# A change to a kernel

A Trainium2 kernel in raw Bass. Each change is traced through the code before it is run; then its result is given, and at the end why.

## The inputs

The reference program's inputs, by name, type and shape:

~~~text
L0_attn_x: float32 [8, 512, 128]
L0_attn_wq1: float32 [64, 64]
L0_attn_bq1: float32 [64]
L0_attn_wk1: float32 [64, 64]
L0_attn_bk1: float32 [64]
L0_attn_wv1: float32 [64, 64]
L0_attn_bv1: float32 [64]
L0_attn_wo1: float32 [64, 64]
L0_attn_bo1: float32 [64]
L0_attn_wq2: float32 [64, 64]
L0_attn_bq2: float32 [64]
L0_attn_wk2: float32 [64, 64]
L0_attn_bk2: float32 [64]
L0_attn_wv2: float32 [64, 64]
L0_attn_bv2: float32 [64]
L0_attn_wo2: float32 [64, 64]
L0_attn_bo2: float32 [64]
L0_attn_g1: float32 [64]
L0_attn_be1: float32 [64]
L0_attn_g2: float32 [64]
L0_attn_be2: float32 [64]
L0_attn_w_ff1: float32 [512, 128]
L0_attn_b_ff1: float32 [512]
L0_attn_w_ff2: float32 [128, 512]
L0_attn_b_ff2: float32 [128]
L0_attn_g_ff: float32 [128]
L0_attn_be_ff: float32 [128]
L0_ffn_Wg: float32 [128, 16]
L0_ffn_w1: float32 [16, 128, 512]
L0_ffn_w2: float32 [16, 512, 128]
L1_attn_Wq: float32 [128, 128]
L1_attn_Wk: float32 [128, 128]
L1_attn_Wv: float32 [128, 128]
L1_attn_Wo: float32 [128, 128]
L1_ffn_gate_w: float32 [8, 128]
L1_ffn_gate_b: float32 [8]
L1_ffn_w0: float32 [8, 256, 128]
L1_ffn_b0: float32 [8, 256]
L1_ffn_w1: float32 [8, 256, 128]
L1_ffn_b1: float32 [8, 256]
L1_ffn_w2: float32 [8, 128, 256]
L1_ffn_b2: float32 [8, 128]
~~~

## The kernel

This version passes the check below. Parts that the changes do not touch are left out, as marked.

~~~python
import math
from contextlib import ExitStack
import numpy as np
import concourse.bass as bass
from concourse import mybir
F32, BF16 = mybir.dt.float32, mybir.dt.bfloat16
U32, I32 = mybir.dt.uint32, mybir.dt.int32
ALU = mybir.AluOpType
ACT = mybir.ActivationFunctionType
AX = mybir.AxisListType
P = 128
NB, S, D = 8, 512, 128
QT = S // P
NT = NB * QT
HD, H = 8, 16
HALF = D // 2
NG = H // 2
# ... lines 18 to 25 left out
MASK = -1.0e30
BIG = 3.0e38
E0, F0 = 16, 512
CAP = NB * S // E0
FC0 = F0 // P
E1, F1, TOP = 8, 256, 2
# ... lines 32 to 83 left out
    order = [2 * g + j for j in range(2) for g in range(NG)]
    return (slopes[order][:, None] * (np.arange(S) - S // 2)[None, :].astype(np.float32)).astype(np.float32)
class Tally:
    def __init__(self, adds):
        self.adds, self.n = adds, {}
    def at(self, name):
        return self.n.get(name, 0)
    def step(self, step):
        for name, k in self.adds(step).items():
            self.n[name] = self.n.get(name, 0) + k
def wait(eng, sem, value):
    if value > 0:
# ... lines 96 to 102 stand in the diff
BANKS, RING, MAX_BANK, SUM_BANK, MISC_BANK = 8, 3, 3, 6, 7
MISC = {
    0: {0: [("zTa", 2)], 1: [("ln3a", -2), ("zT", 2)], 2: [("norm", -1, QT - 1)], 3: [("ln3b", -2), ("shift", 0, 1)], 4: [("q", 2)],
# ... lines 106 to 124 stand in the diff
        (quad, kt), c = divmod(i // 4, QT), i % 4
        return c % 2, False, [(2 * quad + c // 2, kt, 0, S, 0)]
    quad, e = divmod(i, 10)
    slot, j = 2 * quad + e % 4 // 2, e % 2
    if e < 4:
        return j, True, [(slot, t, P * t, P * (t + 1), P * t) for t in range(QT)]
# ... lines 131 to 133 left out
def max_unit(i, layer):
    half, r = divmod(i, UNITS[layer] // 2)
# ... lines 136 to 139 left out
    j, first = 1 - e % 2, QT * half + 2 * quad
# ... lines 141 to 152 left out
def plan(b):
    def live(d):
        return 0 <= b + d < STREAM
    def layer(d):
        return min(b + d, STREAM - 1) // NB
    steps = []
    def add(name, d, arg=0):
# ... lines 160 to 167 stand in the diff
                        add(*step)
        for step in EXTRA.get(b, {}).get(place, []):
            add(*step)
    def fetch(d, half):
        add("fetch", d, (half, NB <= b + d < NB + 2))
    def total(d, group, late):
        add("sum", d, (group, late))
# ... lines 175 to 190 left out
        for at in sorted(late):
            total(*late[at], 0)
    place = 0
# ... lines 194 to 214 left out
def adds(step):
    name, d, arg, layer = step
    both = {"misc": 1, "misc_free": 1}
# ... lines 218 to 221 left out
    table = {
        "load": {"z_in": 16}, "loadx": {"x_in": 16}, "sum": {"summed": 1}, "take": {"taken": 1},
        "norm": {**both, "dve": 1}, "zTa": {}, "zT": both,
        "q": {**both, "split": 1, "pool": 3, "q_out": 16 * PARTS}, "k": {**both, "split": 1, "pool": 3, "k_out": 16 * PARTS},
        "v": both, "z": both, "shift": {**both, "shift_in": 64}, "minus": {"dve": 1 + layer, "minus": 1},
        "onT": both, "yT": both, "ff1": both, "x2T": both, "logits": both,
        "proj": {**both, "dve": 1, "moments": 1, "rstd": 1, "pool": 1} if layer == 0 else both,
# ... lines 229 to 238 stand in the diff
    for b in range(-3, STREAM + 1):
        yield b, plan(b)
def columns(buf):
    at = [0]
    def take(n):
        at[0] += n
        return buf[:, at[0] - n:at[0]]
    return take
def attention(nc, const, psum, banks, strips, late, work, dram, weights, routes, out, experts_of):
    with ExitStack() as ctx:
        def sb(name, shape, dt=F32):
            return ctx.enter_context(nc.sbuf_tensor(f"a_{name}", shape, dt))
        sems = {k: ctx.enter_context(nc.semaphore(f"a_{k}")) for k in (
            "z_in", "x_in", "scores", "probs", "summed", "taken", "misc", "misc_free", "split",
            "q_out", "k_out", "strips0", "strips1", "max_in", "max_out", "minus", "shift_in", "moments", "rstd",
            "y", "yb", "s", "rows", "gate_in", "gate_tanh", "gate_out",
            "x2", "x2_out", "xn2", "xn2_out", "dve", "pool")}
        ps_sum, ps_misc = banks[:, SUM_BANK, :], banks[:, MISC_BANK, :]
        q_strip, k_strip, v_aug = strips["q"], strips["k"], strips["v"]
        probs = [sb(f"probs{i}", [P, 4, S]) for i in range(2)]
        probs_c = sb("probs_c", [P, 4, S // 2])
        z_in, z_T = sb("z_in", [P, QT, D]), [sb(f"z_T{i}", [P, S]) for i in range(2)]
# ... lines 261 to 275 stand in the diff
        z_both = others[TOP:]
        take = columns(work)
        x_in, x2, s0_out, xn2, y3, y, yb, t0, t1, t2 = (take(S).rearrange("p (t d) -> p t d", t=QT) for _ in range(10))
        y_T, xn2_T, hid = take(S), take(S), take(FC0 * S).rearrange("p (c n) -> p c n", c=FC0)
        s1_out = resid
        norms = {k: (sb(f"{k}_stats", [P, n, 6]), sb(f"{k}_moments", [P, n, 2]), sb(f"{k}_veps", [P, n]), sb(f"{k}_rstd", [P, n]))
                 for k, n in (("proj", 2 * QT), ("ff2", QT), ("ln3a", QT))}
# ... lines 283 to 294 left out
        (experts0_sems, experts0), (experts1_sems, experts1) = experts_of(ctx, probs)
        routed = ((experts0_sems["placed"], experts0_sems["weighed"]), (experts1_sems["slots"], experts1_sems["weighed"]))
        with nc.Block() as block:
            @block.sync
            def _(sp):
                n = Tally(adds)
                for b, steps in batches():
# ... lines 302 to 305 left out
                    for step in steps:
                        name, d, arg, layer = step
                        at = b + d - NB * layer
                        par = (b + d) % 2
                        if name == "load":
                            wait(sp, sems["misc"], n.at("misc"))
                            if layer == 1:
                                wait(sp, sems["xn2_out"], 16 * (at + 1))
                            sp.dma_start(z_in[:], z_src[layer][at]).then_inc(sems["z_in"], 16)
                        if name == "loadx":
                            if layer == 1:
                                wait(sp, sems["x2_out"], 16 * (at + 1))
                            sp.dma_start(x_in[:], x_src[layer][at]).then_inc(sems["x_in"], 16)
                        if name in ("q", "k"):
                            wait(sp, sems["strips1"], n.at("strips1"))
                            wait(sp, sems["split"], n.at("split") + 1)
                            order = (0, 0, 0, 1, 1, 2) if name == "q" else (0, 1, 2, 0, 1, 0)
                            for a in range(PARTS):
                                sp.dma_start(dram[name][par][:, a, :, :],
                                             parts[name][:, order[a], :]).then_inc(sems[f"{name}_out"], 16)
                        if name == "fetch":
                            half, first = arg
# ... lines 328 to 332 left out
                            for j in range(2):
                                for k, strip in (("q", q_strip), ("k", k_strip)):
                                    sp.dma_start(strip[par][STRIP * j:STRIP * j + ROW_ALIBI, slots, :],
                                                 dram[k][par][HD * j:HD * (j + 1), :, slots, :].rearrange("r a g n -> (r a) g n")
                                                 ).then_inc(sems[f"strips{half}"], 16)
                            if first:
                                for j in range(2):
                                    sp.dma_start(k_strip[par][STRIP * j + ROW_ALIBI:STRIP * j + ROW_SHIFT, slots, :],
                                                 dram["alibi"][NG * j + QT * half:NG * j + QT * (half + 1)].rearrange("g r n -> r g n")
                                                 ).then_inc(sems[f"strips{half}"], 16)
                        if name == "shift":
                            wait(sp, sems["misc_free"], n.at("misc_free") + 1)
                            for j in range(2):
                                for a in range(2):
# ... lines 347 to 356 stand in the diff
                            wait(sp, sems["xn2"], n.at("xn2") + 1)
                            sp.dma_start(xn_dst[at], xn2[:]).then_inc(sems["xn2_out"], 16)
                        n.step(step)
                wait(sp, sems["x2_out"], n.at("x2_out"))
                wait(sp, sems["xn2_out"], n.at("xn2_out"))
            @block.tensor
            def _(pe):
                n = Tally(adds)
                def claim():
                    wait(pe, sems["misc_free"], n.at("misc_free"))
                def rows(j, end):
                    return slice(STRIP * j, STRIP * j + end)
                for b, steps in batches():
# ... lines 370 to 372 left out
                    if b == 1 or b == MIX1:
                        wait(pe, sems["probs"], n.at("probs"))
                        wait(pe, sems["max_out"], n.at("max_out"))
                        claim()
                        (experts0 if b == 1 else experts1)["tiles_tensor"](pe)
                    for step in steps:
                        name, d, arg, layer = step
                        causal = layer == 1
                        par = (b + d) % 2
                        if name == "unit":
# ... lines 383 to 386 left out
                            half, jm, masked_m, max_pieces = max_unit(mi, max_layer) if mi is not None else (0, 1, False, [])
# ... lines 388 to 394 left out
                            def max_piece(i):
                                slot, qt, lo, hi, at = max_pieces[i]
# ... lines 397 to 407 left out
                            if mi is not None:
                                if mi % (UNITS[max_layer] // 2) == 0:
                                    wait(pe, sems[f"strips{half}"], n.at(f"strips{half}"))
                                wait(pe, sems["max_out"], n.at("max_out") - (RING - 1))
# ... lines 412 to 445 left out
                        if name == "norm":
# ... lines 447 to 450 left out
                            mm.then_inc(sems["misc"], 1)
# ... lines 452 to 456 left out
                        if name == "zT" and layer == 0:
# ... lines 458 to 461 left out
                            mm.then_inc(sems["misc"], 1)
                        if name == "zT" and layer == 1:
# ... lines 464 to 467 left out
                            mm.then_inc(sems["misc"], 1)
                        if name in ("q", "k"):
                            claim()
                            pe.matmul(ps_misc, w_of[layer][name][:], z_T[par][:], start=True, stop=True).then_inc(sems["misc"], 1)
                        if name in ("v", "z"):
# ... lines 473 to 476 left out
                            mm.then_inc(sems["misc"], 1)
                        if name == "shift":
                            wait(pe, sems["minus"], n.at("minus"))
                            claim()
                            for t in range(QT):
                                mm = pe.matmul(ps_misc[0:2 * NG, t * P:(t + 1) * P], minus[:, t, :], ident_bf[:], start=True, stop=True)
                            mm.then_inc(sems["misc"], 1)
                        if name == "onT":
                            claim()
# ... lines 486 to 492 stand in the diff
                            mm.then_inc(sems["misc"], 1)
                        if name == "yT":
                            wait(pe, sems["y"], n.at("y"))
                            claim()
                            for t in range(QT):
                                mm = pe.transpose(ps_misc[:, t * P:(t + 1) * P], y[:, t, :], ident[:])
                            mm.then_inc(sems["misc"], 1)
                        if name == "ff1":
                            claim()
                            pe.matmul(ps_misc, w_ff1[:, arg * P:(arg + 1) * P], y_T[:], start=True, stop=True).then_inc(sems["misc"], 1)
                        if name in ("ff2a", "ff2"):
# ... lines 504 to 508 left out
                            if name == "ff2":
                                mm.then_inc(sems["misc"], 1)
                        if name == "count":
                            claim()
                            experts1["route_tensor"](pe).then_inc(sems["misc"], 1)
                        if name == "x2T":
# ... lines 515 to 518 left out
                            mm.then_inc(sems["misc"], 1)
                        if name == "logits":
# ... lines 521 to 523 left out
                            mm.then_inc(sems["misc"], 1)
                        n.step(step)
            @block.scalar
            def _(act):
                n = Tally(adds)
                for b, steps in batches():
                    if b == -1:
                        experts0["route_scalar"](act)
                    if b == 1:
                        experts0["tiles_scalar"](act)
                    if b == MIX1:
# ... lines 535 to 540 stand in the diff
                            bank = banks[:, n.at("scores") % RING, :]
                            wait(act, sems["summed"], n.at("summed"))
                            wait(act, sems["scores"], n.at("scores") + 1)
                            e = si % 10
                            if layer == 0:
                                act.activation(probs[si // 4 % 2][:, si % 4, :], bank, ACT.Exp).then_inc(sems["probs"], 1)
                            elif e < 8:
                                act.activation(probs[e // 4][:, e % 4, :], bank, ACT.Exp).then_inc(sems["probs"], 1)
                            else:
                                act.activation(probs_c[:, e - 8:4:2, :], bank.rearrange("p (k n) -> p k n", k=2), ACT.Exp).then_inc(sems["probs"], 1)
                        if name == "take":
                            wait(act, sems["summed"], n.at("summed"))
                            act.activation(o_strip[arg % 2][:], ps_sum, ACT.Copy).then_inc(sems["taken"], 1)
                        if name in ("zT", "onT", "yT", "x2T"):
                            wait(act, sems["misc"], n.at("misc") + 1)
                            dst = {"zT": z_T[par], "onT": o_T, "yT": y_T, "x2T": xn2_T}[name]
                            act.activation(dst[:], ps_misc, ACT.Copy).then_inc(sems["misc_free"], 1)
                        if name == "shift":
                            wait(act, sems["misc"], n.at("misc") + 1)
                            wait(act, sems["shift_in"], n.at("shift_in"))
                            act.activation(shift[:], ps_misc[0:2 * NG, :], ACT.Copy).then_inc(sems["misc_free"], 1)
                        if name == "v":
                            wait(act, sems["misc"], n.at("misc") + 1)
                            wait(act, sems["summed"], n.at("summed"))
                            act.activation(v_aug[par][:, :, :, 0:HD], ps_misc.rearrange("p (t h v) -> p t h v", t=QT, h=H),
# ... lines 566 to 572 stand in the diff
                            wait(act, sems["misc"], n.at("misc") + 1)
# ... lines 574 to 585 stand in the diff
            def _(dve):
                n = Tally(adds)
                linked = [0]
                def link(op):
                    linked[0] += 1
                    op.then_inc(sems["dve"], 1)
                    wait(dve, sems["dve"], n.at("dve") + linked[0])
# ... lines 593 to 601 left out
                for b, steps in batches():
# ... lines 603 to 611 left out
                    for step in steps:
                        name, d, arg, layer = step
                        at = b + d - NB * layer
                        par = (b + d) % 2
                        linked[0] = 0
                        if name == "unit" and arg[1] is not None:
                            _, mi, max_layer = arg
                            bank = banks[:, MAX_BANK + n.at("max_in") % RING, :]
                            half, j, _, pieces = max_unit(mi, max_layer)
                            slot, qt, *_ = pieces[0]
# ... lines 622 to 648 stand in the diff
                            link(dve.reciprocal(o_den[:], v[:, :, :, HD]))
                            o = o_norm[par][:, :, 4 * HD * arg:4 * HD * (arg + 1)].rearrange("p t (c v) -> p t c v", c=4)
                            dve.tensor_tensor(o, v[:, :, :, 0:HD], o_den[:].unsqueeze(3).broadcast_to([P, QT, 4, HD]),
                                              ALU.mult).then_inc(sems["misc_free"], 1)
                        if name == "z":
                            wait(dve, sems["misc"], n.at("misc") + 1)
                            dve.tensor_tensor(resid[par][:], ps_misc.rearrange("p (t d) -> p t d", t=QT),
                                              bo[:].unsqueeze(1).broadcast_to([P, QT, D]), ALU.add).then_inc(sems["misc_free"], 1)
                        if name == "proj" and layer == 0:
                            wait(dve, sems["misc"], n.at("misc") + 1)
                            dve.tensor_tensor(y0[:], ps_misc.rearrange("p (t d) -> p t d", t=QT), resid[par][:],
                                              ALU.add).then_inc(sems["misc_free"], 1)
                            wait(dve, sems["misc_free"], n.at("misc_free") + 1)
                            moments_of("proj", y0, HALF, 2 * QT)
                        if name == "ff2":
                            wait(dve, sems["misc"], n.at("misc") + 1)
                            wait(dve, sems["yb"], n.at("yb"))
                            dve.tensor_tensor(t0[:], ps_misc.rearrange("p (t d) -> p t d", t=QT), yb[:],
                                              ALU.add).then_inc(sems["misc_free"], 1)
                            wait(dve, sems["misc_free"], n.at("misc_free") + 1)
# ... lines 669 to 683 stand in the diff
                        if name == "logits":
                            wait(dve, sems["misc"], n.at("misc") + 1)
                            dve.tensor_tensor(routes[1]["logits"][:, QT * at:QT * (at + 1), :], ps_misc[:, 0:QT * E1].rearrange("p (t e) -> p t e", t=QT),
                                              bg[:].unsqueeze(1).broadcast_to([P, QT, E1]), ALU.add).then_inc(sems["misc_free"], 1)
                        assert linked[0] == n.adds(step).get("dve", 0), (step, linked[0])
                        n.step(step)
            @block.gpsimd
            def _(pool):
                n = Tally(adds)
                linked = [0]
                def link(op):
                    linked[0] += 1
                    op.then_inc(sems["pool"], 1)
                    wait(pool, sems["pool"], n.at("pool") + linked[0])
# ... lines 698 to 704 left out
                for b, steps in batches():
# ... lines 706 to 709 left out
                    for step in steps:
                        name, d, arg, layer = step
# ... lines 712 to 715 left out
                        if name in ("q", "k"):
                            a, full, r = parts[name], whole[name], rest
                            wait(pool, sems[f"{name}_out"], n.at(f"{name}_out"))
                            wait(pool, sems["misc_free"], n.at("misc_free") + 1)
# ... lines 720 to 722 left out
                            pool.tensor_tensor(a[:, 2, :], r[:], a[:, 1, :], ALU.subtract).then_inc(sems["split"], 1)
                        if name in norms and layer == 0:
                            inverse_deviation(name)
                        if name == "ln1":
# ... lines 727 to 734 left out
                            pool.tensor_tensor(y[:], y3[:], bcast(be12), ALU.add).then_inc(sems["y"], 1)
                            wait(pool, sems["y"], n.at("y") + 1)
                            pool.tensor_tensor(yb[:], y[:], bcast(b_ff2), ALU.add).then_inc(sems["yb"], 1)
                        if name == "ln2":
# ... lines 739 to 744 left out
                            pool.tensor_tensor(s0_out[:], t2[:], bcast(be_ff), ALU.add).then_inc(sems["s"], 1)
# ... lines 746 to 752 left out
                        if name == "gather":
                            wait(pool, routed[layer][0], 1)
                            wait(pool, sems["gate_in"], n.at("gate_in"))
# ... lines 756 to 760 left out
                        if name == "gate":
# ... lines 762 to 765 left out
                            if layer == 0:
                                pool.tensor_tensor(z[:], rows[0][:], per(0), ALU.mult).then_inc(sems["gate_in"], 1)
                            else:
                                pool.tensor_tensor(z_both[0][:], rows[0][:], per(0), ALU.mult)
                                link(pool.tensor_tensor(z_both[1][:], rows[1][:], per(1), ALU.mult))
                                pool.tensor_tensor(z[:], z_both[0][:], z_both[1][:], ALU.add).then_inc(sems["gate_in"], 1)
# ... lines 772 to 785 stand in the diff
def first_best(dve, link, logits, experts, number, best, flag, first, onehot):
    def per(t):
        return t[:].unsqueeze(2).broadcast_to([P, NT, experts])
    numbers = number.unsqueeze(1).broadcast_to([P, NT, experts])
    link(dve.tensor_reduce(best[:], logits, AX.X, ALU.max))
    link(dve.tensor_tensor(flag[:], logits, per(best), ALU.is_ge))
    link(dve.tensor_tensor(flag[:], flag[:], numbers, ALU.mult))
    link(dve.tensor_reduce(first[:], flag[:], AX.X, ALU.min))
    link(dve.tensor_tensor(onehot[:], numbers, per(first), ALU.is_equal))
def places(dve, link, read, before, totals, run, pos):
    link(dve.tensor_copy(run[0][:], totals))
    a, b, k = 0, 1, 1
    while k < NT:
        dve.tensor_copy(run[b][:, 0:k, :], run[a][:, 0:k, :])
        link(dve.tensor_tensor(run[b][:, k:NT, :], run[a][:, k:NT, :], run[a][:, 0:NT - k, :], ALU.add))
        a, b, k = b, a, 2 * k
    link(dve.tensor_tensor(pos[:], run[a][:], totals, ALU.subtract))
    read(dve.tensor_tensor(pos[:], pos[:], before, ALU.add))
    return run[a]
def pipelined(eng, count, lead):
    first = 5
# ... lines 807 to 823 left out
def normalise0(nc, const, psum, strips, dram, w, tokens, logits, weights, loads):
    with ExitStack() as ctx:
        def sb(name, shape, dt=F32):
            return ctx.enter_context(nc.sbuf_tensor(f"n0_{name}", shape, dt))
        names = ("consts", "const", "moments", "rstd", "xn", "xn_out", "xT", "xnT", "scored", "zeroed0",
                 *(f"x_in{i}" for i in range(4)), "row_fill", "rows_out", "strips", "weights", "positions", "bv_wide", "bv_out", "dve", "pool")
        sems = {k: ctx.enter_context(nc.semaphore(f"n0_{k}")) for k in names}
# ... lines 831 to 837 left out
        pos, pos_rest, pos_parts = sb("pos", [H, S]), sb("pos_rest", [H, S]), sb("pos_parts", [H, 3, S], BF16)
# ... lines 839 to 843 left out
        with nc.Block() as block:
            @block.sync
            def _(sp):
                for i in range(LOADS):
                    sp.dma_start(x_all[:, i * PER:(i + 1) * PER, :], x_src[:, i * PER:(i + 1) * PER, :]).then_inc(sems[f"x_in{i}"], 16)
# ... lines 849 to 854 left out
                for i in range(2):
                    for j in range(2):
                        for k, rows, at, n in (("q", "ones", ROW_ALIBI, ROW_SHIFT - ROW_ALIBI), ("k", "zeros", ROW_ALIBI, ROW_SHIFT - ROW_ALIBI),
                                               ("k", "ones", ROW_SHIFT, ROW_END - ROW_SHIFT)):
                            sp.dma_start(strips[k][i][STRIP * j + at:STRIP * j + at + n, :, :],
                                         rows_of[rows][0:n * NG, :]).then_inc(sems["rows_out"], 16)
# ... lines 861 to 869 left out
            def _(pe):
# ... lines 871 to 885 left out
                pe.matmul(ps_scores[:, 1, 0:D], bv_wide[:], weights["by_layer"][0]["o"][:], start=True, stop=True).then_inc(sems["bv_out"], 1)
            @block.scalar
            def _(act):
                for b in range(NB):
# ... lines 890 to 892 left out
                    act.activation(xn_T[b % 2][:], ps_max[:, b % 2, :], ACT.Copy).then_inc(sems["xnT"], 1)
            @block.vector
            def _(dve):
                linked = [0]
                def link(op):
                    linked[0] += 1
                    op.then_inc(sems["dve"], 1)
                    dve.wait_ge(sems["dve"], linked[0])
                link(dve.memset(const["ones"][:], 1.0))
                dve.memset(const["minus_half"][:], -0.5).then_inc(sems["const"], 1)
                for i in range(LOADS):
                    at = slice(i * PER, (i + 1) * PER)
                    dve.wait_ge(sems[f"x_in{i}"], 16)
# ... lines 906 to 937 left out
            def _(pool):
# ... lines 939 to 941 left out
                half = const["minus_half"]
# ... lines 943 to 950 left out
SEND = ((0, 12), (12, 22), (22, NT))
def made_of(work):
    return work[:, WORK - 4 * CAP * D // P:WORK]
def experts0(nc, ctx, xn_all, work, scratch, logits, send_at, const, psum, dram, w, route):
    def sb(name, shape, dt=F32):
        return ctx.enter_context(nc.sbuf_tensor(f"m0_{name}", shape, dt))
# ... lines 957 to 959 left out
    sems = {k: ctx.enter_context(nc.semaphore(f"m0_{k}")) for k in names}
    ps_scores, ps_max, ps_sum, ps_misc = psum
# ... lines 962 to 974 left out
    best, first, loc, start, valid, slot, send = (take(NT) for _ in range(7))
# ... lines 976 to 981 left out
    def tiles_sync(sp):
# ... lines 983 to 987 left out
        def store(e, par):
# ... lines 989 to 992 left out
        sp.wait_ge(sems["sent"], 16 * NT)
# ... lines 994 to 1015 left out
    def tiles_tensor(pe):
# ... lines 1017 to 1025 left out
        for k, par, fixed in pipelined(pe, E0, 2):
            if fixed is None or fixed < E0:
                pe.wait_ge(sems[f"w_in{par}"], uses(k, par, 32) + 32)
                pe.wait_ge(sems["rowsT_out"], k + 1)
                for c in range(FC0):
                    bank, at = 2 * (par % 2) + c // 2, CAP * (c % 2)
# ... lines 1032 to 1057 left out
        for k, par, fixed in pipelined(act, E0, 2):
# ... lines 1059 to 1066 left out
    def route_vector(dve):
        linked = [0]
        def link(op):
            linked[0] += 1
            op.then_inc(sems["dve"], 1)
            dve.wait_ge(sems["dve"], linked[0])
        number = const["all"][:, C_EXP0:C_EXP0 + E0]
# ... lines 1074 to 1091 left out
        dve.tensor_copy(route["at"][0][:], slot[:]).then_inc(sems["placed"], 1)
# ... lines 1093 to 1100 left out
        for k, par, fixed in pipelined(dve, E0, 2):
# ... lines 1102 to 1117 left out
                                    xn_all[:, t, :], None).then_inc(sems["sent"], 16)
        if part == len(SEND) - 1:
            pool.wait_ge(sems["sent"], 16 * NT)
# ... lines 1121 to 1126 left out
def experts1(nc, ctx, xn_all, work, const, psum, dram, w, route):
    def sb(name, shape, dt=F32):
        return ctx.enter_context(nc.sbuf_tensor(f"m1_{name}", shape, dt))
# ... lines 1130 to 1132 left out
    sems = {k: ctx.enter_context(nc.semaphore(f"m1_{k}")) for k in names}
    ps_scores, ps_max, ps_sum, ps_misc = psum
    logits, weight, at = route["logits"], route["weight"], route["at"]
# ... lines 1136 to 1148 left out
    onehot = [take_early(NT * E1).rearrange(by_expert, e=E1) for i in range(TOP + 1)]
    best, first, slot = [take_early(NT) for i in range(2)], take_early(NT), take_early(NT)
# ... lines 1151 to 1154 left out
    sent = dram["sent1"].rearrange("(n t p) d -> n p t d", t=CT1, p=P)
# ... lines 1156 to 1165 left out
    def tiles_sync(sp):
# ... lines 1167 to 1171 left out
        def tokens(k, par):
            sp.dma_start(rows[par][:], one(sent, k)).then_inc(sems[f"rows_in{par}"], 16)
        def store(k, par):
# ... lines 1175 to 1178 left out
        sp.wait_ge(sems["sent"], 16 * NT * TOP)
# ... lines 1180 to 1210 left out
        for k, par, fixed in pipelined(pe, TILES1, 2):
# ... lines 1212 to 1235 left out
    def tiles_scalar(act):
        def rows_out(k, par):
            act.wait_ge(sems["rowsT"], k + 1)
            act.activation(rows_T[par][:], ps_max[:, 0, 0:SLOTS1], ACT.Copy).then_inc(sems["rowsT_out"], 1)
        for k in range(2):
            rows_out(k, k)
        for k, par, fixed in pipelined(act, TILES1, 2):
# ... lines 1243 to 1251 left out
            if fixed is None or fixed < TILES1 - 2:
                rows_out(k + 2, (par + 2) % 4)
    linked = [0]
    def linking(dve):
        def link(op):
            linked[0] += 1
# ... lines 1258 to 1268 stand in the diff
        dve.tensor_tensor(gap[:], best[1][:], best[0][:], ALU.subtract).then_inc(sems["gap"], 1)
    def place_vector(dve, read, value):
        link = linking(dve)
        def last_read(op):
# ... lines 1273 to 1279 stand in the diff
        link(dve.tensor_copy(ends[0][:], used[:]))
        a, b, k = 0, 1, 1
        while k < E1:
            dve.tensor_copy(ends[b][:, 0:k], ends[a][:, 0:k])
            link(dve.tensor_tensor(ends[b][:, k:E1], ends[a][:, k:E1], ends[a][:, 0:E1 - k], ALU.add))
            a, b, k = b, a, 2 * k
        link(dve.tensor_tensor(past[:], const["all"][0:1, C_TILE:C_TILE + TILES1].unsqueeze(2).broadcast_to([1, TILES1, E1]),
                               ends[a][0:1, :].unsqueeze(1).broadcast_to([1, TILES1, E1]), ALU.is_ge))
# ... lines 1288 to 1294 stand in the diff
            link(dve.tensor_tensor(flag[:], pos[:], onehot[i][:], ALU.mult))
            link(dve.tensor_reduce(slot[:], flag[:], AX.X, ALU.add))
            op = dve.tensor_copy(at[i][:], slot[:])
            if i == 0:
                link(op)
        op.then_inc(sems["slots"], 1)
    def weigh_vector(dve):
        dve.wait_ge(sems["gap_exp"], 1)
        dve.tensor_scalar(divisor[:], gap_exp[:], 1.0, 2.0, ALU.add, ALU.mult).then_inc(sems["weighed"], 1)
# ... lines 1304 to 1306 left out
        dve.tensor_tensor(weight[1][:], gap_exp[:], weight[0][:], ALU.mult).then_inc(sems["weighed"], 1)
    def tiles_vector(dve):
        for k, par, fixed in pipelined(dve, TILES1, 2):
# ... lines 1310 to 1316 left out
            if fixed != 0:
                last = (par + 3) % 4
                dve.wait_ge(sems["made"], k)
                if fixed is None or fixed > 4:
                    dve.wait_ge(sems[f"stored{last}"], uses(k - 1, last, 16))
                dve.tensor_tensor(made[last][:], made_bank[last % 2][:, 0:CT1 * D].rearrange("p (t d) -> p t d", t=CT1),
                                  pack[last][:, B2_AT:B2_AT + D].unsqueeze(1).broadcast_to([P, CT1, D]), ALU.add).then_inc(sems["made_out"], 1)
    def send_pool(pool, part):
# ... lines 1325 to 1340 stand in the diff
    with ExitStack() as ctx:
        def sb(name, shape, dt=F32):
            return ctx.enter_context(nc.sbuf_tensor(name, shape, dt))
        def ps(name, shape):
            return ctx.enter_context(nc.psum_tensor(name, shape, F32))
# ... lines 1346 to 1363 left out
        routes = [{"at": [sb(f"at{n}{i}", [P, NT], U32) for i in range(k)], "weight": [sb(f"weight{n}{i}", [P, NT]) for i in range(k)]}
                  for n, k in ((0, 1), (1, TOP))]
        work = sb("work", [P, WORK])
        logits0 = made_of(work)[:, 7 * NT:7 * NT + NT * E0].rearrange("p (t e) -> p t e", t=NT)
        routes[1]["logits"] = sb("logits1", [P, NT, E1])
# ... lines 1369 to 1383 left out
def layout(v):
    f = {k: np.asarray(a) for k, a in v.items()}
    order = np.arange(P).reshape(NG, 2, HD).transpose(1, 2, 0).reshape(P)
# ... lines 1387 to 1390 left out
    def both(name):
# ... lines 1392 to 1420 left out
~~~

## The check

Each version is built for the chip and then run in the instruction-level simulator with its race detector on. The run must end, and the outputs must be finite and agree with the reference within bounds. A version can fail by a data race, a semaphore race, a deadlock, NaN or inf, wrong values, a read of memory that it has not written, or a refusal by the build. The simulator fills memory that was never written with NaN and refuses most reads of bytes that still belong to an earlier tile.

## Change 1, to the kernel above

~~~diff
--- before.py
+++ after.py
@@ -96,7 +96,7 @@
         eng.wait_ge(sem, value)
 STREAM = 2 * NB
 ROUTE1 = NB + 1
-MIX1 = NB + 3
+MIX1 = NB + 4
 QUADS = H // 4
 UNITS = (H * QT, 10 * QUADS)
 PLACES = 32
@@ -106,19 +106,36 @@
         5: [("onT", -1)], 6: [("k", 2)], 7: [("proj", -1), ("gather", -1)], 8: [("v", 1), ("load", 3)], 9: [("ln1", -1), ("x2T", -2)],
         10: [("norm", 0, 0)], 11: [("logits", -2)], 12: [("z", 1)], 15: [("yT", -1)], 16: [("fetch", 2, 0), ("ff1", -1, 0)],
         17: [("ff1", -1, 1)], 18: [("norm", 0, 1)], 19: [("ff1", -1, 2)], 20: [("ff1", -1, 3)], 21: [("shift", 1, 0)],
-        22: [("gate", -1), ("ff2a", -1)], 23: [("ff2", -1)], 25: [("ln2", -1)], 26: [("norm", 0, 2)], 28: [("mix", -1)]},
+        22: [("gate", -1), ("ff2a", -1)], 23: [("ff2", -1)], 24: [("tanh", -1)], 25: [("ln2", -1)], 26: [("norm", 0, 2), ("gz", -1)], 28: [("mix", -1)],
+        30: [("store", -1)]},
     1: {0: [("zT", 2)], 2: [("shift", 0, 1)], 3: [("q", 2)], 4: [("norm", -1, QT - 1)], 5: [("k", 2)], 7: [("onT", -1)],
-        8: [("v", 1), ("load", 3)], 12: [("norm", 0, 0)], 16: [("fetch", 2, 0)], 17: [("proj", -1)], 19: [("shift", 1, 0)], 20: [("norm", 0, 1)],
+        8: [("v", 1), ("load", 3)], 10: [("proj", -1)], 12: [("norm", 0, 0)], 16: [("fetch", 2, 0)], 19: [("shift", 1, 0)], 20: [("norm", 0, 1)],
         28: [("norm", 0, 2)]},
 }
+LAST0 = {
+    **MISC[0], 7: [("proj", -1)], 11: [("gather", -1), ("logits", -2)], 15: [], 16: [("fetch", 2, 0)], 17: [("yT", -1)], 18: [("norm", 0, 1), ("ff1", -1, 0)],
+    19: [("ff1", -1, 1)], 20: [("ff1", -1, 2)], 21: [("shift", 1, 0), ("ff1", -1, 3)], 22: [("gate", -1)], 23: [("ff2a", -1)], 24: [("ff2", -1)], 25: [("tanh", -1), ("ln2", -1)],
+    26: [], 28: [("gz", -1)], 30: [("mix", -1)], 31: [("store", -1)],
+}
+def mixed(d, *at):
+    names = (("loadx", "gather"), ("gate",), ("tanh",), ("gz",), ("mix",), ("store",))
+    places = {}
+    for place, steps in zip(at, names):
+        places.setdefault(place, []).extend((name, d) for name in steps)
+    return places
+def merged(*tables):
+    places = {}
+    for table in tables:
+        for place, steps in table.items():
+            places.setdefault(place, []).extend(steps)
+    return places
 EXTRA = {
-    ROUTE1: {12: [("choose", 0)], 14: [("count", 0)], 15: [("send", 0, 0)], 20: [("weigh", 0)]},
-    ROUTE1 + 1: {7: [("send", 0, 1)], 18: [("send", 0, 2)]},
-    MIX1: {0: [("loadx", -3), ("gather", -3)], 10: [("gate", -3)], 14: [("mix", -3)],
-           15: [("loadx", -2), ("gather", -2)], 26: [("gate", -2)], 30: [("mix", -2)]},
-    MIX1 + 1: {0: [("loadx", -2), ("gather", -2)], 10: [("gate", -2)], 14: [("mix", -2)],
-               17: [("loadx", -1), ("gather", -1)], 26: [("gate", -1)], 30: [("mix", -1)]},
-    **{b: {8: [("loadx", -1), ("gather", -1)], 24: [("gate", -1)], 30: [("mix", -1)]} for b in range(MIX1 + 2, STREAM + 1)},
+    ROUTE1: {12: [("choose", 0, 0)], 15: [("choose", 0, 1)], 18: [("count", 0)], 21: [("place", 0, 1)], 24: [("place", 0, 2)],
+             27: [("weigh", 0)], 28: [("send", 0, 0)]},
+    ROUTE1 + 1: {7: [("send", 0, 1)], 15: [("send", 0, 2)], 23: [("send", 0, 3)], 30: [("send", 0, 4)]},
+    ROUTE1 + 2: {7: [("send", 0, 5)], 15: [("send", 0, 6)], 23: [("send", 0, 7)]},
+    **{MIX1 + i: merged(mixed(i - 4, 0, 8, 11, 13, 14, 17), mixed(i - 3, 15, 24, 27, 29, 30, 31)) for i in range(3)},
+    STREAM - 1: merged(mixed(-1, 0, 8, 11, 13, 14, 17), mixed(0, 18, 25, 28, 30)),
 }
 def score_unit(i, layer):
     if layer == 0:
@@ -160,8 +177,10 @@
         steps.append((name, d, arg, layer(d)))
     def misc(place):
         for k in range(2):
-            for step in MISC[k].get(place, []):
-                if live(step[1]) and layer(step[1]) == k:
+            for step in (LAST0 if b == NB and k == 0 else MISC[k]).get(place, []):
+                if b == STREAM and step[0] == "proj":
+                    add("final", -1)
+                elif live(step[1]) and layer(step[1]) == k:
                     if step[0] == "fetch":
                         fetch(*step[1:])
                     else:
@@ -229,10 +248,10 @@
         "ln1": {"pool": 3, "y": 1, "yb": 1}, "ff2a": {},
         "ff2": {**both, "dve": 1, "moments": 1, "rstd": 1, "pool": 1},
         "ln2": {"pool": 2, "s": 1}, "gather": {"rows": 16 * QT * (1 if layer == 0 else TOP)},
-        "gate": {"gate_in": 1, "gate_tanh": 1, "pool": 0 if layer == 0 else 1},
-        "mix": {"gate_out": 1, "pool": 1, "x2": 1, "x2_out": 16},
+        "gate": {"gate_in": 1, "pool": 0 if layer == 0 else 1}, "tanh": {"gate_tanh": 1}, "gz": {"gate_out": 1},
+        "mix": {"pool": 1, "x2": 1}, "store": {"x2_out": 16}, "final": {**both, "x2": 1, "x2_out": 16},
         "ln3a": {"dve": 1, "moments": 1, "rstd": 1, "pool": 1}, "ln3b": {"xn2": 1, "xn2_out": 16},
-        "choose": {}, "count": both, "weigh": {}, "send": {},
+        "choose": {}, "count": both, "place": {}, "weigh": {}, "send": {},
     }
     return table[name]
 def batches():
@@ -261,15 +280,15 @@
         whole = {k: sb(f"{k}_whole", [P, S]) for k in "qk"}
         parts = {k: sb(f"{k}_parts", [P, 3, S], BF16) for k in "qk"}
         rest = sb("rest", [P, S])
-        neg_max = sb("neg_max", [P, 2, NG, QT])
-        neg_block = sb("neg_block", [P, 2, NG, QT * QT])
+        neg_max = sb("neg_max", [P, 2, QT, NG])
+        neg_block = sb("neg_block", [P, 2, QT, NG, QT])
         minus = sb("minus", [P, QT, 2 * NG], BF16)
         shift = sb("shift", [2 * NG, S], BF16)
         o_strip = [sb(f"o_strip{i}", [P, S]) for i in range(2)]
         o_norm = [sb(f"o_norm{i}", [P, QT, D]) for i in range(2)]
         o_den = sb("o_den", [P, QT, 4])
         o_T = sb("o_T", [P, S])
-        resid = [sb(f"resid{i}", [P, QT, D]) for i in range(2)]
+        resid = [sb(f"resid{i}", [P, QT, D]) for i in range(3)]
         z, e_out, gz, sg, *others = (late[:, QT * i:QT * (i + 1), :] for i in range(NB))
         gathered = (others[:1], others[:TOP])
         y0, y1, y2 = others[1:]
@@ -347,10 +366,10 @@
                                     r, src = STRIP * j + ROW_SHIFT + a, NG * a + QT * j
                                     sp.dma_start(q_strip[par][r:r + 1, arg * QT:(arg + 1) * QT, :],
                                                  shift[src:src + QT, :]).then_inc(sems["shift_in"], 16)
-                        if name == "mix":
-                            wait(sp, sems["x2"], n.at("x2") + 1)
+                        if name in ("store", "final"):
+                            wait(sp, sems["x2"], n.at("x2") + (name == "final"))
                             sp.dma_start(x_dst[layer][at], x2[:]).then_inc(sems["x2_out"], 16)
-                        if name == "choose":
+                        if name == "choose" and arg == 0:
                             wait(sp, sems["xn2_out"], n.at("xn2_out"))
                             experts1["route_sync"](sp)
                         if name == "ln3b":
@@ -486,7 +505,7 @@
                             for t in range(QT):
                                 mm = pe.transpose(ps_misc[:, t * P:(t + 1) * P], o_norm[par][:, t, :], ident[:])
                             mm.then_inc(sems["misc"], 1)
-                        if name == "proj":
+                        if name in ("proj", "final"):
                             claim()
                             for t in range(QT):
                                 mm = pe.matmul(ps_misc[:, t * P:(t + 1) * P], o_T[:, t * P:(t + 1) * P], w_of[layer]["o"][:], start=True, stop=True)
@@ -535,6 +554,7 @@
                         experts1["tiles_scalar"](act)
                     for step in steps:
                         name, d, arg, layer = step
+                        at = b + d - NB * layer
                         causal, par = layer == 1, (b + d) % 2
                         if name == "unit" and arg[0] is not None:
                             si = arg[0]
@@ -566,7 +586,7 @@
                                            ACT.Copy).then_inc(sems["misc_free"], 1)
                         if name in ("q", "k"):
                             wait(act, sems["misc"], n.at("misc") + 1)
-                            wait(act, sems["split"], n.at("split"))
+                            wait(act, sems["split"], n.at("split") - 1)
                             act.activation(whole[name][:], ps_misc, ACT.Identity, bias=0.0 if causal else bqk[name][:, 0:1],
                                            scale=SCALE if name == "q" else 1.0).then_inc(sems["misc_free"], 1)
                         if name == "ff1":
@@ -574,12 +594,12 @@
                             act.activation(hid[:, arg, :], ps_misc, ACT.Relu, bias=b_ff1[:, arg:arg + 1]).then_inc(sems["misc_free"], 1)
                         if name == "proj" and layer == 1:
                             wait(act, sems["misc"], n.at("misc") + 1)
-                            wait(act, sems["x2"], n.at("x2"))
-                            act.activation(s1_out[par][:].rearrange("p t d -> p (t d)"), ps_misc, ACT.Copy).then_inc(sems["misc_free"], 1)
+                            wait(act, sems["x2"], NB + at - 2)
+                            act.activation(s1_out[at % 3][:].rearrange("p t d -> p (t d)"), ps_misc, ACT.Copy).then_inc(sems["misc_free"], 1)
                         if name == "count":
                             experts1["route_scalar"](act)
-                        if name == "gate":
-                            wait(act, sems["gate_in"], n.at("gate_in") + 1)
+                        if name == "tanh":
+                            wait(act, sems["gate_in"], n.at("gate_in"))
                             act.activation(e_out[:], z[:], ACT.Tanh).then_inc(sems["gate_tanh"], 1)
                         n.step(step)
             @block.vector
@@ -622,27 +642,26 @@
                             hd, e = QT * j + slot % QT, mi % 10
                             wait(dve, sems["max_in"], n.at("max_in") + 1)
                             if max_layer == 0:
-                                dve.tensor_reduce(neg_max[:, half, hd, qt:qt + 1], bank, AX.X, ALU.max, negate=True).then_inc(sems["max_out"], 1)
+                                dve.tensor_reduce(neg_max[:, half, qt, hd:hd + 1], bank, AX.X, ALU.max, negate=True).then_inc(sems["max_out"], 1)
                             elif e < 4:
-                                dve.tensor_reduce(neg_block[:, half, hd, 0:QT * QT:QT], bank.rearrange("p (t n) -> p t n", t=QT),
+                                dve.tensor_reduce(neg_block[:, half, :, hd, 0], bank.rearrange("p (t n) -> p t n", t=QT),
                                                   AX.X, ALU.max, negate=True).then_inc(sems["max_out"], 1)
                             elif e < 8:
-                                dve.tensor_reduce(neg_block[:, half, hd, :].rearrange("p (t k) -> p t k", t=QT)[:, 2:4, 1:3],
+                                dve.tensor_reduce(neg_block[:, half, 2:4, hd, 1:3],
                                                   bank.rearrange("p (t k n) -> p t k n", t=2, k=2),
                                                   AX.X, ALU.max, negate=True).then_inc(sems["max_out"], 1)
                             else:
-                                dve.tensor_reduce(neg_block[:, half, hd:hd + 2, QT + 1:QT * QT:2 * QT + 2], bank.rearrange("p (h t n) -> p h t n", h=2, t=2),
+                                dve.tensor_reduce(neg_block[:, half, 1:4:2, hd:hd + 2, 3].rearrange("p t h -> p h t"), bank.rearrange("p (h t n) -> p h t n", h=2, t=2),
                                                   AX.X, ALU.max, negate=True).then_inc(sems["max_out"], 1)
                         if name == "minus":
                             wait(dve, sems["max_out"], n.at("max_out"))
                             wait(dve, sems["shift_in"], n.at("shift_in"))
                             best = neg_max[:, arg, :, :]
                             if layer == 1:
-                                link(dve.tensor_reduce(best.rearrange("p h t -> p (h t)"),
-                                                       neg_block[:, arg, :, :].rearrange("p h (t k) -> p (h t) k", t=QT), AX.X, ALU.min))
-                            whole_max = best.rearrange("p h t -> p t h")
-                            link(dve.tensor_copy(minus[:, :, 0:NG], whole_max))
-                            dve.tensor_tensor(minus[:, :, NG:2 * NG], whole_max, minus[:, :, 0:NG], ALU.subtract).then_inc(sems["minus"], 1)
+                                link(dve.tensor_reduce(best.rearrange("p t h -> p (t h)"),
+                                                       neg_block[:, arg, :, :, :].rearrange("p t h k -> p (t h) k"), AX.X, ALU.min))
+                            link(dve.tensor_copy(minus[:, :, 0:NG], best))
+                            dve.tensor_tensor(minus[:, :, NG:2 * NG], best, minus[:, :, 0:NG], ALU.subtract).then_inc(sems["minus"], 1)
                         if name == "norm":
                             wait(dve, sems["misc"], n.at("misc") + 1)
                             v = ps_misc.rearrange("p (t c v) -> p t c v", t=QT, c=4)
@@ -669,15 +688,25 @@
                             moments_of("ff2", t0, D, QT)
                         if name == "choose":
                             wait(dve, sems["misc_free"], n.at("misc_free"))
-                            experts1["choose_vector"](dve)
+                            experts1["choose_vector"](dve, arg)
                         if name == "count":
                             wait(dve, sems["misc"], n.at("misc") + 1)
                             experts1["place_vector"](dve, sems["misc_free"], n.at("misc_free") + 1)
+                        if name == "place":
+                            experts1["tile_vector" if arg == 1 else "slot_vector"](dve)
                         if name == "weigh":
                             experts1["weigh_vector"](dve)
-                        if name == "mix":
+                        if name == "gz":
                             wait(dve, sems["gate_tanh"], n.at("gate_tanh"))
                             dve.scalar_tensor_tensor(gz[:], e_out[:], 1.0, z[:], ALU.add, ALU.mult).then_inc(sems["gate_out"], 1)
+                        if name == "final":
+                            wait(dve, sems["misc"], n.at("misc") + 1)
+                            wait(dve, sems["gate_out"], n.at("gate_out"))
+                            dve.tensor_tensor(sg[:], ps_misc.rearrange("p (t d) -> p t d", t=QT), gz[:], ALU.mult).then_inc(sems["misc_free"], 1)
+                            wait(dve, sems["misc_free"], n.at("misc_free") + 1)
+                            wait(dve, sems["x_in"], n.at("x_in"))
+                            wait(dve, sems["x2_out"], n.at("x2_out"))
+                            dve.tensor_tensor(x2[:], sg[:], x_in[:], ALU.add).then_inc(sems["x2"], 1)
                         if name == "ln3a":
                             wait(dve, sems["x2"], n.at("x2"))
                             moments_of("ln3a", x2, D, QT)
@@ -772,14 +801,14 @@
                         if name == "send":
                             experts1["send_pool"](pool, arg)
                         if name == "mix":
-                            wait(pool, sems["gate_out"], n.at("gate_out") + 1)
+                            wait(pool, sems["gate_out"], n.at("gate_out"))
                             wait(pool, sems["x_in"], n.at("x_in"))
                             wait(pool, sems["x2_out"], n.at("x2_out"))
                             if layer == 0:
                                 wait(pool, sems["s"], n.at("s"))
                             else:
                                 wait(pool, sems["misc_free"], n.at("misc_free"))
-                            link(pool.tensor_tensor(sg[:], gz[:], (s0_out if layer == 0 else s1_out[par])[:], ALU.mult))
+                            link(pool.tensor_tensor(sg[:], gz[:], (s0_out if layer == 0 else s1_out[at % 3])[:], ALU.mult))
                             pool.tensor_tensor(x2[:], sg[:], x_in[:], ALU.add).then_inc(sems["x2"], 1)
                         assert linked[0] == n.adds(step).get("pool", 0), (step, linked[0])
                         n.step(step)
@@ -1258,11 +1287,13 @@
             op.then_inc(sems["dve"], 1)
             dve.wait_ge(sems["dve"], linked[0])
         return link
-    def choose_vector(dve):
+    def choose_vector(dve, part):
         link = linking(dve)
         number = const["all"][:, C_EXP1:C_EXP1 + E1]
-        first_best(dve, link, logits[:], E1, number, best[0], flag, first, onehot[0])
-        link(dve.scalar_tensor_tensor(rest[:], onehot[0][:], MASK, logits[:], ALU.mult, ALU.add))
+        if part == 0:
+            first_best(dve, link, logits[:], E1, number, best[0], flag, first, onehot[0])
+            link(dve.scalar_tensor_tensor(rest[:], onehot[0][:], MASK, logits[:], ALU.mult, ALU.add))
+            return
         first_best(dve, link, rest[:], E1, number, best[1], flag, first, onehot[1])
         link(dve.tensor_tensor(onehot[2][:], onehot[0][:], onehot[1][:], ALU.add))
         dve.tensor_copy(onehot_bf[:], onehot[2][:]).then_inc(sems["chosen"], 1)
@@ -1273,7 +1304,10 @@
             op.then_inc(read, 1)
             dve.wait_ge(read, value)
         before, totals = (ps_misc[:, i * NT * E1:(i + 1) * NT * E1].rearrange(by_expert, e=E1) for i in range(2))
-        total = places(dve, link, last_read, before, totals, run, pos)
+        assert places(dve, link, last_read, before, totals, run, pos) is run[1]
+    def tile_vector(dve):
+        link = linking(dve)
+        total = run[1]
         link(dve.tensor_tensor(filled[:], total[:, NT - 1, :].unsqueeze(2).broadcast_to([P, E1, FILLS]),
                                const["all"][:, C_FILL:C_FILL + FILLS].unsqueeze(1).broadcast_to([P, E1, FILLS]), ALU.is_gt))
         link(dve.tensor_reduce(used[:], filled[:], AX.X, ALU.add))
@@ -1288,7 +1322,10 @@
         link(dve.tensor_reduce(tile_e[:], past[:], AX.X, ALU.add))
         link(dve.tensor_scalar(tile_e[:], tile_e[:], float(E1 - 1), None, ALU.min))
         dve.tensor_copy(tile_expert[:], tile_e[:]).then_inc(sems["tiles"], 1)
-        link(dve.tensor_tensor(ends[b][:], ends[a][:], used[:], ALU.subtract))
+        link(dve.tensor_tensor(ends[0][:], ends[a][:], used[:], ALU.subtract))
+    def slot_vector(dve):
+        link = linking(dve)
+        b = 0
         link(dve.tensor_scalar(ends[b][:], ends[b][:], float(SLOTS1), None, ALU.mult))
         link(dve.tensor_tensor(pos[:], pos[:], ends[b][:].unsqueeze(1).broadcast_to([P, NT, E1]), ALU.add))
         for i in range(TOP):
@@ -1325,16 +1362,16 @@
         if part == 0:
             pool.wait_ge(sems["all_in"], 16)
             pool.wait_ge(sems["slots"], 1)
-        for t in range(*SEND[part]):
+        for t in range(QT * part, QT * (part + 1)):
             for i in range(TOP):
                 pool.indirect_dma_start(dram["sent1"], bass.IndirectOffsetOnAxis(ap=at[i][:, t:t + 1], axis=0),
                                         xn_all[:, t, :], None).then_inc(sems["sent"], 16)
-        if part == len(SEND) - 1:
-            pool.wait_ge(sems["sent"], 16 * NT * TOP)
     def done_pool(pool):
+        pool.wait_ge(sems["sent"], 16 * NT * TOP)
         for i in range(4):
             pool.wait_ge(sems[f"stored{i}"], 16 * (TILES1 // 4))
     parts = (route_sync, tiles_sync, route_tensor, tiles_tensor, route_scalar, tiles_scalar, choose_vector, place_vector,
+             tile_vector, slot_vector,
              weigh_vector, tiles_vector, send_pool, done_pool)
     return sems, {f.__name__: f for f in parts}
 def build(nc, w, out):
~~~

### Trace

1. Hunks in order.
 - `MIX1` goes from 11 to 12.
 - The `MISC` tables move `proj` of layer 1 from place 17 to 10. They add `tanh`, `gz` and `store`. `LAST0` serves b=8, and `EXTRA` is rebuilt with `mixed` and `merged`.
 - `misc()` puts in `final` at b=16.
 - `adds` splits `gate`/`mix` over `gate_tanh`, `gate_out`, `x2` and `x2_out`.
 - `neg_max`/`neg_block` change layout. `resid` grows to 3 buffers, 2 KiB more per partition.
 - On sync, the store moves from `mix` to `store`/`final`, and `choose` is guarded by arg.
 - PE: `final` shares the `proj` matmul.
 - ACT: `at` is added, the `split` wait drops by one, `proj` of layer 1 waits on `x2` by a formula and writes `s1_out[at % 3]`, and `tanh` is its own step.
 - DVE: the maxima use new indices, and `choose`, `place`, `gz` and `final` change.
 - Pool: the `mix` waits and `s1_out[at % 3]` change.
 - experts1: choose and place are split, `send` has 8 parts, and the `sent` wait moves to `done_pool`.

2. Layout of the maxima. Is each index still written where it is read? In layer 0, `neg_max[:, half, qt, hd:hd + 1]` fills (t,h), and `minus` copies `best` as [P, QT, NG]. In layer 1, e<4 writes k=0 for all t. Then e<8 writes t=2,3 with k=1,2. The rest write t=1,3 with k=3, as `[:, half, 1:4:2, hd:hd + 2, 3]`. The old index QT+1=5 is t=1,k=1, and 5+10=15 is t=3,k=3. The old stop 16 and step 10 thus gave (1,1) and (3,3), while the new code gives (1,3) and (3,3). The reduction is a min over k of t, so (1,1) and (1,3) are interchangeable provided the unused entries are initialised alike. The lines that initialise `neg_block` are left out, so this stays open.

3. `split` wait. For q of one batch, the counts run q,k,q,k. `whole["q"]` was last read by the q split, which is split number n-1 when n have been issued. `n.at("split") - 1` covers exactly that. For the first k the value is 0, which `wait` skips. The Pool runs its steps in order, and `split` is on the last op of the step. Closed.

4. The experts1 split. `places` starts with a=0 and swaps for k=1,2,4,8,16 while k<32 (NT=32). Five swaps leave a=1, so `is run[1]` holds. In `tile_vector`, k=1,2,4 over E1=8 is three swaps, giving a=1, b=0. The new `ends[0]` is therefore the old `ends[b]`, and `slot_vector` sets b=0. `linking` shares `linked`, so its values stay cumulative. `send` parts 0..7 cover t=0..31. `tiles_sync` still waits on `sent`. This closes.

5. `final` at b=16. `MISC[0]` place 7 and `MISC[1]` place 10 both hold `proj`, and the new branch precedes the layer test. Could `final` come twice? If every place is visited at b=16, yes. The first copy uses the old `o_T`. The second waits for `x2_out` and stores to the same rows afterwards, so the last data are right. Both copies are counted by `adds`. The loop over places at b=16 is left out, but neither reading gives a certain fault.

6. `gz` and `e_out` reuse. `gz` is written after `gate_tanh`. The earlier reader of `gz` is the Pool `mix`, which is in Pool order before the next `gate`. That `gate` raises `gate_in`, which `tanh` waits for. A chain exists for each overwrite.

7. `s1_out`, three buffers. ACT at `proj` of layer 1 does `wait(act, sems["x2"], NB + at - 2)`. Buffer at%3 was used by at-3, whose `mix` brings `x2` to 8+(at-3)+1 = NB+at-2. As a guard against overwriting, the value is exact. Which trips does it allow?
 - b=9: d=-1, stream index 8, at=0, value 6. Met, since layer 0 gives 8.
 - b=10: at=1, value 7. Met.
 - b=11: at=2, value 8. The layer 0 mixes run at b=1..8, one each, and the last is at place 30 of `LAST0`. Met.
 - b=12: at=12-1-8=3, value 9. This needs the first layer 1 mix.

8. When does that mix run? `MIX1 + 0` = 12 with `mixed(-4, 0, 8, 11, 13, 14, 17)`: `loadx`/`gather` at place 0, `gate` at 8, `tanh` at 11, `gz` at 13, `mix` at 14, all for 12-4=8, which is at=0. No earlier batch holds a layer 1 mix, because EXTRA for 9, 10 and 11 has only routing and sends, and `MISC[1]` has no mix. So `x2` is 8 when b=12 reaches place 10.

9. Could the mix run ahead of ACT's wait? Pool `mix` waits `gate_out` up to `n.at("gate_out")`. That is raised by DVE in `gz`, which waits `gate_tanh` at `n.at`. That is raised by ACT in `tanh` at place 11. ACT executes its stream in order, and `proj` at place 10 stands before `tanh` at place 11 in the same `steps`. ACT waits for x2>=9, x2 waits for the Pool, the Pool waits for DVE, and DVE waits for ACT. The cycle closes on every schedule. The layer test in `misc` admits this `proj`: layer(-1)=min(11,15)//8=1, and it is live. The ScalarE queue is strict FIFO by the Trainium skill's page on PSUM, so nothing overtakes.

10. Was this so before? The old wait was `n.at("x2")`, counting only mixes already in the list, and `proj` was at place 17, after the `mix` at 14. Moving `proj` to 10 and `MIX1` to 12 makes four values live in three buffers.

11. `x_in`, the remaining place. Sync at b=12 issues `loadx` for at=0 at place 0 and for at=1 at place 15. The only wait on the second is `x2_out` >= 32, long met. The old `mix` step on sync waited for `x2` before the next `loadx`, but the new `store` stands at 17. So nothing orders the second DMA after the Pool read at place 14, nor after the first DMA's write. The Trainium skill's DMA page says two DMAs on one queue are not ordered at completion. This is a genuine hazard. However, the Pool read is never reached, because the cycle of step 9 blocks it. Only the pair of writes from one sync queue remains, and whether the detector reports that pair is less certain than the stop.

12. Weighing. The cycle at b=12, place 10 is fixed by arithmetic on printed lines: 9 is needed, 8 is available, and the ninth increment lies behind the waiting engine. The `x_in` race is second; it could be reported earlier if the two queued writes are held unordered. The forecast is a hang in which ACT waits on `x2`, with a data race as the alternative.

Verdict before the run: it deadlocks (chance of passing: 3 in 100).

### Result

The version failed with a data race.

~~~text
RaceCondition: Single-core race (core 0)
WRITE(work) without proper synchronization with prior op WRITE(work) that updates a_x_in to 144, but this WRITE only waited on a_x_in >= 128. Both are SDMA packets (numbered per (queue, engine) ring, over the whole run, in the order their producers registered them): prior is packets on HWDGE queue of SP (qSPDynamicHW) engines 0,1,2,3,4,5,6,7,8,9,10,11,12,13,14,15 (#669 on engine 0); current is packets on HWDGE queue of SP (qSPDynamicHW) engines 0,1,2,3,4,5,6,7,8,9,10,11,12,13,14,15 (#687 on engine 0): same ring (engine 0), but no packet from #669 up to (not including) #687 carries DMB or WB, a [cut]
Prior Instruction I-1426 :  SP DMACopy wait:S[a_x2_out]>=16 out=[dt.float32@work_set:[[9216, 128], [128, 4], [1, 128]]] in=[dt.float32@x2_set:[[128, 128], [16384, 4], [1, 128]]] queue=qSPDynamicHW mode=Copy oob_is_err=True cce_op=AluOpType.bypass single_packet=False ant_dge_precooked=True  update:S[a_x_in]+=16
Current Instruction I-1452 :  SP DMACopy wait:S[a_x2_out]>=32 out=[dt.float32@work_set:[[9216, 128], [128, 4], [1, 128]]] in=[dt.float32@x2_set+65536:[[128, 128], [16384, 4], [1, 128]]] queue=qSPDynamicHW mode=Copy oob_is_err=True cce_op=AluOpType.bypass single_packet=False ant_dge_precooked=True  update:S[a_x_in]+=16
~~~

## Trying a fix

Step 11 holds: `a_x_in` 144 is the prior I-1426, 128 what current I-1452 counted; the message is cut. `loadx` needs the listed `x2` reads. Step 9's cycle also stands: the first `mix` must precede place 10 while `at` 6's `proj` stays before its own.

~~~diff
--- before.py
+++ after.py
@@ -135,5 +135,5 @@
     ROUTE1 + 1: {7: [("send", 0, 1)], 15: [("send", 0, 2)], 23: [("send", 0, 3)], 30: [("send", 0, 4)]},
     ROUTE1 + 2: {7: [("send", 0, 5)], 15: [("send", 0, 6)], 23: [("send", 0, 7)]},
-    **{MIX1 + i: merged(mixed(i - 4, 0, 8, 11, 13, 14, 17), mixed(i - 3, 15, 24, 27, 29, 30, 31)) for i in range(3)},
+    **{MIX1 + i: merged(mixed(i - 4, 0, 6, 7, 8, 9, 17), mixed(i - 3, 15, 24, 27, 29, 30, 31)) for i in range(3)},
     STREAM - 1: merged(mixed(-1, 0, 8, 11, 13, 14, 17), mixed(0, 18, 25, 28, 30)),
 }
@@ -333,4 +333,5 @@
                             sp.dma_start(z_in[:], z_src[layer][at]).then_inc(sems["z_in"], 16)
                         if name == "loadx":
+                            wait(sp, sems["x2"], n.at("x2"))
                             if layer == 1:
                                 wait(sp, sems["x2_out"], 16 * (at + 1))
~~~

`x2` rises after `mix` has waited for `x_in` and read it, so the new wait orders both the write and the read before the next load. It counts only listed steps, so it adds no cycle. The first `mix` at place 9 supplies the ninth `x2` before `proj` at 10. No space is added. Left-out `gather` and `gate` waits, the initial fill of `neg_block` and a doubled `final` remain risks; a pass is more likely than not. Chance of passing: 70 in 100.

The patched version failed with a data race.

~~~text
RaceCondition: Single-core race (core 0)
WRITE(tokens) without proper synchronization with prior op READ(tokens) which is DVE instruction #1698, but this WRITE is only synchronized with DVE instructions through #1697.
Prior Instruction I-16260 : DVE TensorTensor wait:S[a_x2_out]>=240 out=[dt.float32@work_set+512:[[9216, 128], [1, 512]]] in=[dt.float32@tokens_set+1536:[[4096, 128], [1, 512]], dt.float32@work_set:[[9216, 128], [1, 512]]] op=AluOpType.add  update:S[a_x2]++1
Current Instruction I-16263 : DVE TensorTensor wait:S[a_gate_out]>=16 out=[dt.float32@tokens_set+1536:[[4096, 128], [1, 512]]] in=[dt.float32@ps_banks_set+3584:[[4096, 128], [1, 512]], dt.float32@tokens_set+1024:[[4096, 128], [1, 512]]] op=AluOpType.mult  update:S[a_misc_free]++1
~~~

### A second try, on top of the first

The run shows the `x_in` race and the place 10 stop gone; another fault that they hid now shows. The prior instruction is the DVE add of `final`, waiting for `a_x2_out` 240, which reads `sg`. The current one, with `a_gate_out` 16, is a `final` multiply that writes `sg` again. At `b == STREAM` the new branch tests only the name `proj`, for each `k`: `MISC[0]` gives a `final` at place 7 and `MISC[1]` one at place 10. Step 5 saw both but called the pair harmless. The first also projects the `o_T` left before this batch's `onT`. The second multiply waits for nothing that covers the first add. A repair has to list one `final`, after `onT`; a DVE wait would keep the stale one. The layer test, 15 // 8 = 1, keeps place 10.

~~~diff
--- before.py
+++ after.py
@@ -179,5 +179,5 @@
         for k in range(2):
             for step in (LAST0 if b == NB and k == 0 else MISC[k]).get(place, []):
-                if b == STREAM and step[0] == "proj":
+                if b == STREAM and step[0] == "proj" and layer(step[1]) == k:
                     add("final", -1)
                 elif live(step[1]) and layer(step[1]) == k:
~~~

At `b == STREAM` only `MISC[1]` passes the test, so `sg` and `x2` are written once by `final`, after `onT` has filled `o_T`. All engines read the same list and `adds`, so every count drops by one together and the stores stay at sixteen. The run had already reached the second `final`, which leaves little unseen: the last waits and the values, where the left-out fill of `neg_block` is the main risk. Chance of passing: 88 in 100.

The patched version passed the check.

The last two runs differ only in the layer test, so the pass bears out the single `final` by itself. The `loadx` wait and the earlier first `mix` came in together. Nothing was run on a chip. The patch cures the faults and gives up the duplicate `final` and the first `mix` at place 14. "must precede place 10" is too strong: a fourth `resid` buffer could serve. "has to list one `final`" is too strong as well: a DVE wait on `x2` before the second multiply could order the reported pair, though the useless first `final` would stay. "every count drops by one" is false: `x2_out` drops by 16. The stores fall from seventeen to sixteen, not "stay".

## Why change 1 failed

In the first kernel the sync `mix` step waited `sems["x2"], n.at("x2") + 1` before the next load. That count needs Pool's `mix`, which itself waits for `x_in`. The change moves this wait into `store` at place 17, behind the second load at 15.

The deciding rule is in the message (same ring, no barrier) and in the Trainium skill's DMA page: a later DMA's write is not ordered after an earlier DMA's write on the same queue, and only the full completion increment says that data landed. A chip could therefore mix two row blocks in `x_in` (not run). There the failing version would also hang at b=12.

The second race has its own rule, also from its message: DVE's later write to `sg` needs a wait that covers DVE's own earlier read, since the check does not accept queue order alone. Before the change there was no `final`, and `live(step[1]) and layer(step[1]) == k` let a `proj` in for one `k` only.

The trace in hindsight. Step 11 found the exact pair, and step 12 ranked it second. The slip is in step 12 ("The `x_in` race is second") and in the verdict of a deadlock, after step 11 had already cited the page that leaves the two writes unordered.

What went unchecked was whether sync is held back by ACT's stop at place 10. Sync's last misc-related wait before place 15 is `load` at place 8, needing only steps up to `v`. The `store` comes at 17. So sync can reach the second `loadx` with ACT stuck. Lines 302 to 305 of sync are left out, but the message shows that the second load was issued and that the race came first.

The hang of steps 7 to 9 recounts correctly: 9 needed, 8 available. It was never run by itself. The patched version lacks it, since the first `mix` of each batch from 12 to 14 now stands at place 9, before `proj` at 10.

Step 5 saw the doubled `final` but held that neither reading gives a certain fault. It weighed the data stored and the `x2_out` wait. That wait stands after the write to `sg`, so it does not protect `sg`, and the second run reported exactly that write.

To carry over. When a step is split and its wait moves to a later place, look for any step between the old place and the new one that relied on it, such as a second load into the same buffer. Where a hang is also found, check whether the engine that issues the racing pair gets past it. Where a step may be listed twice, check every buffer it writes, scratch included, and not only its final output.
